# A change to a kernel

A Trainium2 kernel in raw Bass. Each change is traced through the code before it is run; then its result is given, and at the end why.

## The inputs

The reference program's inputs, by name, type and shape:

~~~text
L0_attn_h: float32 [2, 1024, 512]
L0_attn_Wq_c: float32 [512, 128]
L0_attn_Wq_up: float32 [128, 2048]
L0_attn_Wk: float32 [512, 128]
L0_attn_Wv: float32 [512, 128]
L0_attn_W_comp: float32 [8192, 128]
L0_attn_q_norm_w: float32 [128]
L0_attn_k_norm_w: float32 [128]
L0_attn_sink: float32 [16]
L0_attn_Wg: float32 [4, 512, 512]
L0_attn_Wo: float32 [2048, 512]
L0_ffn_wq_gate: int32 [1408, 512]
L0_ffn_s_gate: float32 [1408]
L0_ffn_wq_up: int32 [1408, 512]
L0_ffn_s_up: float32 [1408]
L0_ffn_wq_down: int32 [512, 1408]
L0_ffn_s_down: float32 [512]
L0_c: float32 [2, 512]
L0_wmod: float32 [512, 3072]
~~~

## The kernel

This version passes the check below. Parts that the changes do not touch are left out, as marked.

~~~python
from collections import namedtuple
from contextlib import ExitStack
import concourse.bass as bass
from concourse import mybir
F32 = mybir.dt.float32
F32R = mybir.dt.float32r
U32 = mybir.dt.uint32
I32 = mybir.dt.int32
ALU = mybir.AluOpType
ACT = mybir.ActivationFunctionType
AX = mybir.AxisListType
P = 128
BATCH, SEQ, C = 2, 1024, 512
KC = C // P
TILES = BATCH * SEQ // P
TPB = SEQ // P
CHUNK = 4
CHUNKS = TILES // CHUNK
W = CHUNK * P
H, D, M = 16, 128, 16
HALF = 32
NB = SEQ // M
HG = 4
# ... lines 24 to 30 left out
HB = HID // P
EARLY = 5
AHEAD_WEIGHTS = 2
# ... lines 34 to 42 left out
R = P // 2
K_LOW, K_TAKE, K_INSIDE, K_CMASK = 0, R, 2 * R, 2 * R + 2 * P
SLIDE = NB - NB // TPB
K_PERSIST = K_CMASK + HG * (NB + SLIDE)
# ... lines 47 to 51 left out
def token_rows(x, tile, half):
    first = tile * P + half * R
    rows = x[bass.ds(first, R), :] if not isinstance(tile, int) else x[first:first + R, :]
    return rows.rearrange("(n m) c -> m n c", m=M)
def half_rows(half):
    return slice(half * R, (half + 1) * R)
def build_program(nc, x_in, W_qkv, Wq_up, W_comp, q_w, k_w, sink, W_go,
                  wq_blocks, s_blocks, s_down, cond, wmod, table, out):
    with ExitStack() as whole:
        def sb(scope, name, shape, dt=F32):
            return scope.enter_context(nc.sbuf_tensor(name, shape, dt))
        banks = whole.enter_context(nc.psum_tensor("banks", [P, 8, 512], F32))
        bank = [banks[:, i] for i in range(8)]
        x_mid = nc.dram_tensor("x_mid", [TILES * P, C], F32, kind="Internal").ap()
        dram = lambda name, shape: nc.dram_tensor(name, shape, F32, kind="Internal").ap()
        q_parts = dram("q_parts", [TILES, P, 2, P])
        k_parts = dram("k_parts", [P, 2, BATCH * (TPB + 1) * P])
        v_parts = dram("v_parts", [BATCH * (TPB + 1) * P, 2, P]), dram("v_steps", [TILES * P, 2, P])
# ... lines 70 to 72 left out
        x_tok = x_in.rearrange("b t c -> (b t) c")
        out_tok = out.rearrange("b t c -> (b t) c")
        identity = sb(whole, "identity", [P, P])
        ident = identity[:]
        arena = sb(whole, "arena", [P, 2 * EARLY * C])
# ... lines 78 to 83 left out
        row = sb(whole, "row", [P, BATCH, C])
# ... lines 85 to 88 left out
        for name in ("stat", "var", "rs", "z_done", "tr_mm"):
            norm[name] = whole.enter_context(nc.semaphore("g_" + name))
# ... lines 91 to 96 left out
            norm["hT"] = (sb(after, "hT_even", [P, 2, KC, W], F32R), late_hT)
        w_in = [whole.enter_context(nc.semaphore(f"w_in{h}")) for h in range(AHEAD_WEIGHTS)]
        norm["h_hi"], norm["h_lo"] = (whole.enter_context(nc.semaphore(n)) for n in ("g_h_hi", "g_h_lo"))
        hi_early = whole.enter_context(nc.semaphore("hi_early"))
        mid_out = [whole.enter_context(nc.semaphore(f"mid_out{slot}")) for slot in range(2)]
        with ExitStack() as attn:
            kons = sb(attn, "kons", [P, K_PERSIST])
# ... lines 104 to 106 left out
            with ExitStack() as first:
                own = projection_buffers(sb, first)
            fold = sb(attn, "fold", [P, H, 2, C], F32R)
            wup = sb(attn, "wup", [P, 2, H * D], F32R)
            ga = sb(attn, "ga", [P, BATCH, C])
            with ExitStack() as folding:
                go_raw = sb(folding, "go_raw", [P, 4, 2 * C])
                go = sb(folding, "go", [P, 4, 2, 2 * C], F32R)
                raw_up = sb(folding, "raw_up", [P, H * D])
            with ExitStack() as scope:
                buffers = attention_buffers(sb, scope)
                sem = semaphores(nc, scope)
                front, units = front_programs(
                    sem, banks, bank, own, x_tok, W_qkv, W_comp, W_go, Wq_up, q_w, k_w, sink, cond, wmod, s_down, table, kons,
                    ident, csil, arena, q_parts, k_parts, v_parts, ck_parts, ckq_parts, sinkb, sink_e, fold, ga, wup, modT2,
                    row, norm["z"], go_raw, go, raw_up)
                attention = attention_programs(
                    sem, buffers, units, banks, bank, x_tok, x_mid, q_parts, k_parts, v_parts, ck_parts, ckq_parts, table,
# ... lines 125 to 147 left out
        with ExitStack() as scope:
            sb(scope, "feed_forward", [P, 2 * HB * WB + 2 * 2 * KC * W + W + 4 * W])
            ffn_block(nc, scope, sb, bank, x_mid, out_tok, ident, arena, xs_ffn, xs_in, wq_words, sg, row,
                      modT2, inexact, norm, w_hi, w_lo, w_in, hi_early, mid_out, gus)
Programs = namedtuple("Programs", "sync scalar vector gpsimd tensor")
Units = namedtuple("Units", "load_rest stored late_in rope_in sink_steps up_lo go_lo f_lo sd_done unit high low")
def semaphores(nc, scope, prefix=""):
# ... lines 155 to 159 left out
    def sem(name):
        made.append(nc.alloc_semaphore(prefix + name))
        return made[-1]
    return sem
# ... lines 164 to 170 stand in the diff
UNIT_BANK = (2, 3, 6, 7)
UNIT_FREE = (7, 8, 11, 12)
KV = 2 * D
def projection_buffers(sb, scope):
# ... lines 175 to 185 stand in the diff
        kr=([P, CHUNK], F32), kw_col=([P, 1], F32), qw_col=([P, 1], F32), kqw=([P, 1], F32), kw_row=([P, D], F32),
# ... lines 187 to 226 stand in the diff
        "go_hi", "go_lo", "f_mm", "f_hi", "f_lo", "cols_mm", "gate_mm", "gate_step", "row_step",
        "rows_done", "cols_done"))
    up_hi, up_lo, kqw_done, ckq_hi, ckq_lo = map(sem, ("up_hi", "up_lo", "kqw_done", "ckq_hi", "ckq_lo"))
    keys4 = banks[:, 5:7].rearrange("p b (t n) -> p (b t) n", n=KV)[:, :, 0:D]
    values4 = banks[:, 5:7].rearrange("p b (t n) -> p (b t) n", n=KV)[:, :, D:KV]
# ... lines 232 to 255 stand in the diff
                         W_comp[:, piece * PER_PIECE * KC:(piece + 1) * PER_PIECE * KC]).then_inc(comp_in[piece], 16)
        for b in range(BATCH):
# ... lines 258 to 292 stand in the diff
        repeat_rows(act, csil, silu_rows, rows_done)
        act.dma_start(ident, table[:, K_IDENT:K_IDENT + P]).then_inc(table_in, 16)
        act.dma_start(qw_col[:], q_w.rearrange("(p a) -> p a", a=1)).then_inc(small_in, 16)
        act.dma_start(kw_col[:], k_w.rearrange("(p a) -> p a", a=1)).then_inc(small_in, 16)
# ... lines 297 to 352 stand in the diff
        def fold_high(g):
            act.wait_ge(f_mm, 4 * (g + 1))
            if g == 0:
                act.wait_ge(comp_mm, 1)
            for f in range(HG):
# ... lines 358 to 402 stand in the diff
        act.activation(ck_sq[:], bank[1][:, 0:P], ACT.Square, accum_out=cs1[:, 0:1]).then_inc(ck_act, 1)
        act.wait_ge(ck_pe, 2)
        act.activation(ckT[:], bank[2][:, 0:P], ACT.Copy).then_inc(ck_act, 1)
        act.activation(ckq[:, :, 0], bank[2][:, 0:P].rearrange("p (b n) -> p b n", b=BATCH), ACT.Copy,
                       scale=qw_col[:, 0:1]).then_inc(ckq_hi, 1)
        act.wait_ge(ck_act, 3)
        for b in range(BATCH):
            for half in range(2):
                last = act.activation(ck_dup[:, b, half], ckT[:, b * NB:(b + 1) * NB], ACT.Copy)
        last.then_inc(ck_act, 1)
        go_high(4)
# ... lines 414 to 416 left out
        for n in range(5, STEPS):
            go_high(n)
            if n == 5:
                act.wait_ge(ck_dve, 3)
                act.dma_start(ck_parts.rearrange("b p a n -> p b a n"), ck_pad[:].bitcast(F32)
                              ).then_inc(zero_stored, 16)
                act.wait_ge(ckq_lo, 1)
                act.dma_start(ckq_parts.rearrange("b p a n -> p b a n"), ckq[:].bitcast(F32)).then_inc(zero_stored, 16)
            if n % 4 == 3:
                fold_high(n // 4 - 1)
    def vector(dve):
        dve.memset(zeros[:].bitcast(F32), 0.0).then_inc(zeroed, 1)
# ... lines 429 to 471 stand in the diff
        dve.tensor_tensor(kqw[:], kw_col[:], qw_col[:], ALU.mult).then_inc(kqw_done, 1)
        dve.tensor_scalar(sink_e[:], sinkb[:], SINK_LIMIT, None, ALU.min).then_inc(sink_steps, 1)
        def go_low(n):
            dve.wait_ge(go_hi, n + 1)
            dve.tensor_tensor(go[:, n % 4, 1], go_raw[:, n % 4], go[:, n % 4, 0].bitcast(F32), ALU.subtract).then_inc(go_lo, 1)
        def fold_low(g):
            for f in range(HG):
# ... lines 479 to 504 stand in the diff
        last.then_inc(sd_done, 1)
        dve.wait_ge(ck_pool, 2)
        dve.tensor_scalar(ck_nd[:], bank[1][:, 0:P], cs1[:, 1:2], None, ALU.mult).then_inc(ck_dve, 1)
        dve.wait_ge(ck_dve, 1)
        dve.tensor_tensor(ck_nd[:], ck_nd[:], kw_row[:], ALU.mult).then_inc(ck_dve, 1)
        dve.wait_ge(ckq_hi, 1)
        dve.scalar_tensor_tensor(ckq[:, :, 1], bank[2][:, 0:P].rearrange("p (b n) -> p b n", b=BATCH), qw_col[:, 0:1],
                                 ckq[:, :, 0].bitcast(F32), ALU.mult, ALU.subtract).then_inc(ckq_lo, 1)
        go_low(4)
        dve.wait_ge(ck_act, 5)
        dve.tensor_tensor(ck_pad[:, :, 1], bank[3][:, 0:BATCH * P].rearrange("p (b n) -> p b n", b=BATCH),
                          ck_pad[:, :, 0].bitcast(F32), ALU.subtract).then_inc(ck_dve, 1)
        for n in range(5, STEPS):
            go_low(n)
            if n % 4 == 3:
                fold_low(n // 4 - 1)
    def gpsimd(pool):
        pool.wait_ge(zeroed, 3)
        def inverse_deviation(c):
            pool.wait_ge(var_done, CHUNK * (c + 1))
            if c:
                pool.wait_ge(z_done, CHUNK * c)
            pool.tensor_scalar(rstd[:, :, 0], meanvar[:, :, 1], 1.0, LN_EPS, ALU.mult, ALU.add).then_inc(rstd_done, 1)
# ... lines 528 to 544 stand in the diff
            x = kn[:, c % 2]
            pool.tensor_tensor(ropa[:], x[:, :, 0:2 * HALF], rope[:, :, 0:2 * HALF], ALU.mult).then_inc(k_rope1, 1)
            pool.tensor_tensor(ropb[:, :, 0:HALF], x[:, :, HALF:2 * HALF],
                               rope[:, :, 2 * HALF:3 * HALF], ALU.mult).then_inc(k_rope1, 1)
# ... lines 549 to 562 stand in the diff
        pool.tensor_tensor(cs1[:, 1:2], cs1[:, 1:2], minus_half[:, 0:1], ALU.pow).then_inc(ck_pool, 1)
    def tensor(pe):
        def transpose(c):
            pe.wait_ge(z_done, CHUNK * (c + 1))
            if c:
# ... lines 568 to 575 stand in the diff
            else:
                pe.wait_ge(q_lo, c)
            for k in range(KC):
                pe.wait_ge(h_done, KC * c + k + 1)
                last = pe.matmul(bank[4][:], raw_qc[:, k], hT[:, k, c * CHUNK:(c + 1) * CHUNK].rearrange("p t n -> p (t n)"),
                                 start=(k == 0), stop=(k == KC - 1))
            last.then_inc(qc_mm, 1)
        def key_value(c):
            if c:
                pe.wait_ge(k_scaled, c)
                pe.wait_ge(v_copied, c)
            for t in range(CHUNK):
                for k in range(KC):
                    last = pe.matmul(bank[5 + t // 2][:, (t % 2) * KV:(t % 2 + 1) * KV], hT[:, k, c * CHUNK + t], raw_kv[:, k],
                                     start=(k == 0), stop=(k == KC - 1))
            last.then_inc(kv_mm, 1)
        def key(c):
            pe.wait_ge(k_rope, c + 1)
            if c:
                pe.wait_ge(k_lo, c)
            for t in range(CHUNK):
                last = pe.transpose(bank[7][:, t * P:(t + 1) * P], kn[:, c % 2, t], ident)
            last.then_inc(kT_mm, 1)
        def columns(place, section):
            for q in range(KC):
                n = KC * place + q
                for k in range(KC):
                    last = pe.matmul(bank[1][:, 2 * n:2 * n + 2], section[:, k, q * P:(q + 1) * P], csil[:, k],
                                     start=(k == 0), stop=(k == KC - 1))
            return last
# ... lines 606 to 614 left out
        for n in range(WARM):
            pe.matmul(bank[7][:, 0:2 * P], zeros[:, 0], zeros[:].rearrange("p a n -> p (a n)"), start=True, stop=True)
        pe.wait_ge(csil_done, 1)
        pe.wait_ge(shift_in, 16)
        wide_columns(bank[5], first_two[:, 0])
        pe.wait_ge(scale_in, 16)
        wide_columns(bank[6], first_two[:, 1]).then_inc(mod_mm, 1)
# ... lines 622 to 636 stand in the diff
            pe.wait_ge(comp_in[m // PER_PIECE], 16)
            for k in range(KC):
                last = pe.matmul(bank[0][:, 0:P].rearrange("p (t n) -> p t n", n=PER), comp_raw[:, m, k],
                                 halves[:, k, :, m * PER:(m + 1) * PER], start=(m == 0 and k == 0), stop=(m == M - 1 and k == KC - 1))
            if m == M - 1:
                last.then_inc(comp_mm, 1)
        def fold_step(n):
            g, i = n // 4, n % 4
            pe.wait_ge(go_lo, n + 1)
            if n == 0:
                pe.wait_ge(k_scaled, CHUNKS)
                pe.wait_ge(v_copied, CHUNKS)
                pe.wait_ge(k_lo, CHUNKS)
                pe.wait_ge(gate_out, 2)
            for f in range(HG):
# ... lines 652 to 656 left out
                for u, (a, b) in enumerate(((0, 0), (0, 1), (1, 0))):
                    last = pe.matmul(bank[fold_bank(g) + f][:], go[:, n % 4, a, f * P:(f + 1) * P], go[:, n % 4, b, C:2 * C],
                                     start=(i == 0 and u == 0), stop=(i == 3 and u == 2))
            last.then_inc(f_mm, 1)
        def gate_rows(n, arrived, count):
            pe.wait_ge(arrived, count)
# ... lines 663 to 682 stand in the diff
        pe.transpose(bank[1][:, 0:P], ck_raw[:], ident).then_inc(ck_pe, 1)
        fold_step(1)
        pe.wait_ge(ck_dve, 2)
        pe.transpose(bank[2][:, 0:P], ck_nd[:], ident).then_inc(ck_pe, 1)
        fold_step(2)
        pe.wait_ge(ck_act, 4)
        for b in range(BATCH):
            last = pe.transpose(bank[3][:, b * P:(b + 1) * P], ck_dup[:, b].rearrange("p h n -> p (h n)"), ident)
# ... lines 691 to 702 left out
    def unit_high(act, f):
        act.wait_ge(unit_mm, f + 1)
        act.activation(fold[:, H - HG + f, 0], bank[UNIT_BANK[f]][:], ACT.Copy).then_inc(f_hi, 1)
# ... lines 706 to 717 left out
        last = act.activation(silu_rows[:, :, b * SHARE:(b + 1) * SHARE], csil[:, :, b:b + 1].broadcast_to([P, KC, SHARE]),
                              ACT.Copy)
    last.then_inc(done, 1)
def gate_steps(dve, products, sign, mag, gate, step):
    dve.tensor_scalar(sign, products, 0.0, 2.0, ALU.is_ge, ALU.mult).then_inc(step, 1)
    dve.tensor_scalar(mag, products, -1.0, None, ALU.mult).then_inc(step, 1)
    dve.wait_ge(step, 2)
    dve.tensor_scalar(sign, sign, -1.0, None, ALU.add).then_inc(step, 1)
    dve.scalar_tensor_tensor(mag, products, 0.25, mag, ALU.max, ALU.max).then_inc(step, 1)
    dve.wait_ge(step, 4)
    for b in range(BATCH):
        own = slice(b * SHARE, (b + 1) * SHARE)
        for share in range(BATCH):
            dve.tensor_tensor(gate[share * SHARE:(share + 1) * SHARE, b], sign[own], mag[own], ALU.mult).then_inc(step, 1)
    dve.wait_ge(step, 4 + BATCH * BATCH)
# ... lines 733 to 749 left out
    for part in (over_raw, over_go, over_up, opening):
# ... lines 751 to 753 left out
def attention_programs(sem, buffers, units, banks, bank, x_tok, x_mid, q_parts, k_parts, v_parts, ck_parts, ckq_parts, table, kons,
# ... lines 755 to 758 left out
     v_st, ss, rq, exponent, epsilon, qn, ropb, qT) = (buffers[n] for n in (
         "logits cs prob ws wr cmx csm crs squares_w flag ones pp both aoT y_t x_t pc q_st rope_st k_st v_st "
         "ss rq exponent epsilon qn ropb2 qT").split())
# ... lines 762 to 770 left out
    s = {n: sem("a_" + n) for n in names}
    Q, T, O, Y = bank[4:8]
    T_COMP, T_PROBS = bank[2:4]
    S = banks[:, 0:2].rearrange("p b (u n) -> p (b u) n", n=KEYS)
# ... lines 775 to 827 left out
    def tensor(pe):
# ... lines 829 to 835 left out
        def query(g):
            if opening(g, 0):
                units.unit(pe, 0)
                pe.wait_ge(units.up_lo, 1)
                pe.wait_ge(units.f_lo, 2 * HG + 1)
            if opening(g, 3):
                units.unit(pe, 3)
            wait(pe, f"q_in{g.tile_slot}", g.loaded())
            wait(pe, "q_sc", g.n(1))
            cols = slice(g.j * WG, (g.j + 1) * WG)
            three(Q[:], [((q_st[:, g.tile_slot, 0], q_st[:, g.tile_slot, 1]), (wup[:, 0, cols], wup[:, 1, cols]))]
                  ).then_inc(s["q_mm"], 1)
            for c, f in ((0, 1), (1, 2)):
                if opening(g, c):
                    units.unit(pe, f)
# ... lines 851 to 952 left out
    def scalar(act):
        def out_high(g):
            wait(act, "cv_mm", g.n())
            wait(act, "wp_mm", g.n(2))
            act.activation(by_head(aoT[:, g.slot, 0]), by_unit(O[:]), ACT.Copy).then_inc(s["ao_hi"], 1)
# ... lines 958 to 1030 left out
    def vector(dve):
# ... lines 1032 to 1034 left out
        def compressed_logits(g):
            wait(dve, "sc_mm", g.n())
            wait(dve, "c_sub", g.n(4))
            first = SLIDE if g.starts_batch else NB - g.blocks
# ... lines 1039 to 1139 left out
            dve.tensor_tensor(norm["hT"][0][:, 1, k], full[k % 2], norm["hT"][0][:, 0, k].bitcast(F32), ALU.subtract
                              ).then_inc(norm["h_lo"], 1)
# ... lines 1142 to 1214 left out
            pool.tensor_scalar(norm["rstd"][:], norm["meanvar"][:, :, 1], 1.0, LN_EPS, ALU.mult, ALU.add).then_inc(norm["rs"], 1)
            pool.wait_ge(norm["rs"], 1)
            pool.tensor_tensor(norm["rstd"][:], norm["rstd"][:], norm["minus_half"][:], ALU.pow).then_inc(norm["rs"], 1)
        steps(pool, (3, masked_high), (0, square_sum), (0, rsqrt), (2, compressed_less_max), (5, add_tile),
              (2, over_sum_last), (0, rotate), (2, compressed_over_sum), (0, rotate_rest), after={1: first_deviation})
    def sync(sp):
# ... lines 1221 to 1254 left out
        def load_x(t, slot):
            for half in range(2):
                sp.dma_start(x_t[half_rows(half), slot], token_rows(x_tok, t, half)).then_inc(s[f"x_in{slot}"], 16)
# ... lines 1258 to 1302 left out
def ffn_block(nc, scope, sb, bank, x_mid, out_tok, ident, arena, xs, x_in, wq_words, sg, row, modT, inexact,
              norm, w_hi, w_lo, w_in, hi_early, mid_out, gus):
    sem = semaphores(nc, scope, "g_")
# ... lines 1306 to 1308 left out
    z, stats, meanvar, rstd, minus_half, minus_zero = (norm[n] for n in (
        "z", "stats", "meanvar", "rstd", "minus_half", "minus_zero"))
    stat, var, rs, z_done, tr_mm = (norm[n] for n in ("stat", "var", "rs", "z_done", "tr_mm"))
    hfull, hT = norm["hfull"], norm["hT"]
# ... lines 1313 to 1315 left out
    w_in = w_in + [sem(f"w_in{h}") for h in range(AHEAD_WEIGHTS, HB)]
# ... lines 1317 to 1327 left out
        for slot in range(2):
# ... lines 1329 to 1348 left out
        for slot in range(2):
# ... lines 1350 to 1377 left out
        def transpose(c, k):
            pe.wait_ge(z_done, CHUNK * (c + 1))
            for t in range(CHUNK):
                last = pe.transpose(channel_bank(c, k)[:, t * P:(t + 1) * P], z[:, t, k * P:(k + 1) * P], ident)
            last.then_inc(tr_mm, 1)
# ... lines 1383 to 1417 left out
    def _(act):
        def channels(c, k):
            n, b = KC * c + k, c // (CHUNKS // BATCH)
            act.wait_ge(tr_mm, n + 1)
            if c >= 2:
                act.wait_ge(gu_mm, HB * (c - 1))
            if n:
                act.wait_ge(h_lo, n)
            act.activation(hT[c % 2][:, 0, k], channel_bank(c, k)[:], ACT.Identity, scale=modT[:, KC + k, b:b + 1],
                           bias=modT[:, k, b:b + 1]).then_inc(h_hi, 1)
            act.activation(hfull[:], channel_bank(c, k)[:], ACT.Identity, scale=modT[:, KC + k, b:b + 1],
                           bias=modT[:, k, b:b + 1]).then_inc(h_hi, 1)
# ... lines 1430 to 1433 left out
        for c in range(CHUNKS):
            for h in range(HB):
# ... lines 1436 to 1441 left out
                act.activation(gu[:, n % 2], GU[2 * (n % 2)][:], ACT.Silu,
                               scale=sg[:, 0, h:h + 1]).then_inc(silued, 1)
# ... lines 1444 to 1450 left out
    def _(dve):
# ... lines 1452 to 1469 left out
        def normal(c, tiles):
            dve.wait_ge(rs, 2 * (c + 1))
            if c:
                dve.wait_ge(tr_mm, KC * c)
            for t in tiles:
                if c >= 1:
                    dve.wait_ge(y2, CHUNK * (c - 1))
                dve.tensor_scalar(z[:, t], xs[:, c % 2, t], meanvar[:, t, 0:1], rstd[:, t:t + 1],
                                  ALU.subtract, ALU.mult).then_inc(z_done, 1)
# ... lines 1479 to 1612 left out
~~~

## The check

Each version is built for the chip and then run in the instruction-level simulator with its race detector on. The run must end, and the outputs must be finite and agree with the reference within bounds. A version can fail by a data race, a semaphore race, a deadlock, NaN or inf, wrong values, a read of memory that it has not written, or a refusal by the build. The simulator fills memory that was never written with NaN and refuses most reads of bytes that still belong to an earlier tile.

## Change 1, to the kernel above

~~~diff
--- before.py
+++ after.py
@@ -164,7 +164,6 @@
 WARM = 32
 PIECES_COMP = 4
 PER_PIECE = M // PIECES_COMP
-LAST_KEY = 4
 SHARE = P // BATCH
 STEPS = 16
 GATE_BANK = (4, 3)
@@ -175,11 +174,13 @@
     under_fold = dict(hT=([P, KC, TILES, P], F32), comp_raw=([P, M, KC, D], F32))
     under_wup = dict(raw_qkv=([P, KC, P + KV], F32), ksq=([P, CHUNK, D], F32), kn=([P, 2, CHUNK, D], F32),
                      rope_all=([P, TPB * P], F32))
-    under_ga = dict(q_out=([P, CHUNK, 2, P], F32R))
-    beside_go = dict(gap=([P, 4 * 2 * C + 2 * 2 * 2 * C], F32), mod_cols=([P, 2, KC, C], F32))
-    under_raw_up = dict(v_out=([P, CHUNK, 2, 2, P], F32R))
+    q_half, v_half, k_half = ([P, CHUNK, 2, P], F32R), ([P, CHUNK, 2, 2, P], F32R), ([P, 2, CHUNK, P], F32R)
+    under_ga = dict(q_even=q_half)
+    under_go_raw = dict(x_late=([P, 2, CHUNK, C], F32))
+    under_go = dict(gap=([P, 2 * 2 * 2 * C], F32), q_odd=q_half, v_odd=v_half, k_odd=k_half)
+    under_raw_up = dict(v_even=v_half)
     beyond = dict(
-        k_out=([P, 2, CHUNK, P], F32R), v32=([P, BATCH * (TPB + 1), P], F32), v_less=([P, CHUNK, P], F32),
+        k_even=k_half, v32=([P, BATCH * (TPB + 1), P], F32), v_less=([P, CHUNK, P], F32),
         zeros=([P, 2, P], F32R), ropa=([P, CHUNK, 2 * HALF], F32), ropb=([P, CHUNK, 2 * HALF], F32), sdrow=([P, C], F32),
         ccol=([P, KC, BATCH], F32), modT=([P, 2 * KC, BATCH], F32), stats=([P, CHUNK, 6], F32),
         meanvar=([P, CHUNK, 2], F32), rstd=([P, CHUNK, 1], F32), minus_half=([P, CHUNK], F32), kss=([P, CHUNK], F32),
@@ -187,40 +188,43 @@
         ck_raw=([P, P], F32), ck_sq=([P, P], F32), ck_nd=([P, D], F32), ck_dup=([P, BATCH, 2, NB], F32), cs1=([P, 2], F32),
         ck_pad=([P, BATCH, 2, P], F32R), ckT=([P, BATCH * NB], F32), ckq=([P, BATCH, 2, NB], F32R))
     made = {}
-    for part in (under_fold, under_wup, under_ga, beside_go, under_raw_up, beyond):
+    for part in (under_fold, under_wup, under_ga, under_go_raw, under_go, under_raw_up, beyond):
         for name, (shape, dt) in part.items():
             made[name] = sb(scope, name, shape, dt)
     return made
 def front_programs(sem, banks, bank, own, x_tok, W_qkv, W_comp, W_go, Wq_up, q_w, k_w, sink, cond, wmod,
                    s_down, table, kons, ident, csil, arena, q_parts, k_parts, v_parts, ck_parts, ckq_parts,
                    sinkb, sink_e, fold, ga, wup, modT2, row, rows4, go_raw, go, raw_up):
-    (hT, comp_raw, raw_qkv, ksq, kn, rope_all, q_out, v_out, k_out, v32, v_less, zeros, ropa, ropb, sdrow,
+    (hT, comp_raw, raw_qkv, ksq, kn, rope_all, x_late, v32, v_less, zeros, ropa, ropb, sdrow,
      ccol, modT, stats, meanvar, rstd, minus_half, kss, kr, kw_col, qw_col, kqw, kw_row, ck_raw, ck_sq, ck_nd, ck_dup,
      cs1, ck_pad, ckT, ckq) = (own[n] for n in (
-         "hT comp_raw raw_qkv ksq kn rope_all q_out v_out k_out v32 v_less zeros ropa ropb sdrow ccol "
+         "hT comp_raw raw_qkv ksq kn rope_all x_late v32 v_less zeros ropa ropb sdrow ccol "
          "modT stats meanvar rstd minus_half kss kr kw_col qw_col kqw kw_row ck_raw ck_sq ck_nd ck_dup cs1 "
          "ck_pad ckT ckq").split())
     first_two = comp_raw[:, M // 2:].rearrange("p m k d -> p (m k d)").rearrange("p (n k c) -> p n k c", n=2, k=KC)
     raw_qc, raw_kv = raw_qkv[:, :, 0:P], raw_qkv[:, :, P:]
     TWO = 2 * KC * C
-    xs = arena[:, 0:TWO].rearrange("p (s t c) -> p s t c", s=2, t=CHUNK)
+    x_soon = arena[:, 0:TWO].rearrange("p (s t c) -> p s t c", s=2, t=CHUNK)
+    xs = x_soon[:, 0], x_soon[:, 1], x_late[:, 0], x_late[:, 1]
     silu_rows = arena[:, TWO:TWO + KC * P].rearrange("p (k n) -> p k n", k=KC)
     mod_two = arena[:, 0:TWO].rearrange("p (n k c) -> p n k c", n=2, k=KC)
-    mod_cols = own["mod_cols"]
+    q_out, v_out, k_out = ((own[name + "_even"], own[name + "_odd"]) for name in "qvk")
     gates, sign, mag = rows4[:, 0:2], rows4[:, 2], rows4[:, 3]
     table_in, rope_in, mod_in, w_in, small_in, late_in = map(sem, (
         "table_in", "rope_in", "mod_in", "w_in", "small_in", "late_in"))
-    x_even, x_odd = sem("x_even"), sem("x_odd")
+    x_in = [sem(f"x_in{c}") for c in range(CHUNKS)]
     comp_in = [sem(f"comp_in{r}") for r in range(PIECES_COMP)]
     ring_in = [sem(f"ring_in{r}") for r in range(4)]
-    shift_in, scale_in, cols_in = map(sem, ("shift_in", "scale_in", "cols_in"))
+    shift_in, scale_in = map(sem, ("shift_in", "scale_in"))
+    cols_in = [sem(f"cols_in{n}") for n in range(2)]
     zeroed, csil_done, mod_mm, mod_done = map(sem, ("zeroed", "csil_done", "mod_mm", "mod_done"))
     sink_steps, stats_done, var_done, rstd_done, z_done, hT_mm, h_done = map(sem, (
         "sink_steps", "stats_done", "var_done", "rstd_done", "z_done", "hT_mm", "h_done"))
     qc_mm, kv_mm, v_copied, k_sq, k_sum, k_rs, k_scaled, k_rope1, k_rope, kT_mm = map(sem, (
         "qc_mm", "kv_mm", "v_copied", "k_sq", "k_sum", "k_rs", "k_scaled", "k_rope1", "k_rope", "kT_mm"))
-    q_hi, q_lo, k_hi, k_lo, v_hi, v_lo, v_diff, v_dhi, v_dlo, q_stored, v_stored, k_stored, zero_stored = map(sem, (
-        "q_hi", "q_lo", "k_hi", "k_lo", "v_hi", "v_lo", "v_diff", "v_dhi", "v_dlo", "q_stored", "v_stored", "k_stored", "zero_stored"))
+    q_hi, q_lo, k_hi, k_lo, v_hi, v_lo, v_diff, v_dhi, v_dlo, zero_stored = map(sem, (
+        "q_hi", "q_lo", "k_hi", "k_lo", "v_hi", "v_lo", "v_diff", "v_dhi", "v_dlo", "zero_stored"))
+    q_stored, v_stored, k_stored = ([sem(f"{name}_stored{slot}") for slot in range(2)] for name in "qvk")
     gate_out, unit_mm, sd_done = map(sem, ("gate_out", "unit_mm", "sd_done"))
     comp_mm, ck_act, ck_pe, ck_dve, ck_pool = map(sem, ("comp_mm", "ck_act", "ck_pe", "ck_dve", "ck_pool"))
     go_hi, go_lo, f_mm, f_hi, f_lo, cols_mm, gate_mm, gate_step, row_step, rows_done, cols_done = map(sem, (
@@ -232,24 +236,19 @@
     def load_go(sp, n):
         if n >= 4:
             sp.wait_ge(go_lo, n - 3)
+        else:
+            sp.wait_ge(hT_mm, KC * (3 + n // 2))
         sp.dma_start(go_raw[:, n % 4], W_go[:, n]).then_inc(ring_in[n % 4], 16)
     def load_rest(sp):
         for n in range(STEPS - HG, STEPS):
             load_go(sp, n)
     def stored(sp):
         sp.wait_ge(zero_stored, 16 * (2 * BATCH + 2))
-        sp.wait_ge(q_stored, 16 * CHUNKS)
-        sp.wait_ge(v_stored, 2 * 16 * CHUNKS)
-        sp.wait_ge(k_stored, 16 * CHUNKS)
+        for slot in range(2):
+            sp.wait_ge(q_stored[slot], 16 * CHUNKS // 2)
+            sp.wait_ge(v_stored[slot], 2 * 16 * CHUNKS // 2)
+            sp.wait_ge(k_stored[slot], 16 * CHUNKS // 2)
     def sync(sp):
-        def load_x(c):
-            slot = c % 2
-            if c >= 2:
-                sp.wait_ge(hT_mm, c - 1)
-            for t in range(CHUNK):
-                for half in range(2 if c else 1):
-                    sp.dma_start(xs[half_rows(half), slot, t], token_rows(x_tok, c * CHUNK + t, half)
-                                 ).then_inc((x_even, x_odd)[slot], 16)
         def load_comp(piece):
             at = slice(piece * PER_PIECE, (piece + 1) * PER_PIECE)
             sp.dma_start(comp_raw[:, at].rearrange("p m k d -> p (m k) d"),
@@ -258,35 +257,36 @@
             sp.dma_start(ccol[:, :, b], cond[b].rearrange("(k p) -> p k", p=P), allow_slow_non_contiguous=True
                          ).then_inc(mod_in, 16)
         sp.dma_start(first_two[:, 0], wmod[:, 0]).then_inc(shift_in, 16)
-        load_x(0)
+        load_x(sp, 0, 0)
         sp.dma_start(first_two[:, 1], wmod[:, 1]).then_inc(scale_in, 16)
         sp.dma_start(raw_qkv[:], W_qkv).then_inc(w_in, 16)
-        load_x(1)
+        for c in range(1, CHUNKS):
+            load_x(sp, c, 0)
         for piece in range(PIECES_COMP // 2):
             load_comp(piece)
-        load_x(2)
         sp.wait_ge(mod_mm, 1)
         for piece in range(PIECES_COMP // 2, PIECES_COMP):
             load_comp(piece)
-        load_x(3)
+        sp.wait_ge(hT_mm, KC * 2)
+        sp.dma_start(mod_two[:, 0], wmod[:, 2]).then_inc(w_in, 16)
+        sp.dma_start(mod_two[:, 1], wmod[:, 5]).then_inc(mod_in, 16)
         for n in range(4):
             load_go(sp, n)
-        for n in range(2):
-            sp.dma_start(mod_cols[:, n], wmod[:, 3 + n]).then_inc(cols_in, 16)
-        sp.wait_ge(hT_mm, CHUNKS - 1)
-        sp.dma_start(mod_two[:, 0], wmod[:, 2]).then_inc(w_in, 16)
-        sp.wait_ge(hT_mm, CHUNKS)
-        sp.dma_start(mod_two[:, 1], wmod[:, 5]).then_inc(mod_in, 16)
         sp.dma_start(sdrow[:], s_down.partition_broadcast(P)).then_inc(small_in, 16)
         for n in range(4, 6):
             load_go(sp, n)
-        sp.wait_ge(v_stored, 2 * 16 * CHUNKS)
+        sp.wait_ge(v_stored[0], 2 * 16 * CHUNKS // 2)
         sp.dma_start(raw_up[:], Wq_up).then_inc(late_in, 16)
+        for n in range(2):
+            sp.wait_ge(gate_mm, n + 1)
+            sp.dma_start(mod_two[:, n], wmod[:, 3 + n]).then_inc(cols_in[n], 16)
         for n in range(6, STEPS - HG):
             load_go(sp, n)
+    def load_x(queue, c, half):
+        for t in range(CHUNK):
+            queue.dma_start(xs[c][half_rows(half), t], token_rows(x_tok, c * CHUNK + t, half)).then_inc(x_in[c], 16)
     def scalar(act):
-        for t in range(CHUNK):
-            act.dma_start(xs[half_rows(1), 0, t], token_rows(x_tok, t, 1)).then_inc(x_even, 16)
+        load_x(act, 0, 1)
         act.wait_ge(mod_in, 16 * BATCH)
         act.activation(csil[:], ccol[:], ACT.Silu).then_inc(csil_done, 1)
         act.wait_ge(csil_done, 1)
@@ -297,56 +297,63 @@
         act.dma_start(kw_row[:], k_w.partition_broadcast(P)).then_inc(small_in, 16)
         for h in range(2):
             act.dma_start(sinkb[half_rows(h)], sink[h].partition_broadcast(R)).then_inc(small_in, 16)
+        for c in range(1, CHUNKS):
+            load_x(act, c, 1)
         act.wait_ge(mod_mm, 1)
         act.activation(modT[:, 0:KC], wide_column(bank[5]), ACT.Copy).then_inc(mod_done, 1)
         act.activation(modT[:, KC:2 * KC], wide_column(bank[6]), ACT.Identity, bias=1.0).then_inc(mod_done, 1)
         act.wait_ge(mod_done, 2)
         def channels(c, b):
-            act.wait_ge(hT_mm, c + 1)
             for k in range(KC):
+                act.wait_ge(hT_mm, KC * c + k + 1)
                 act.activation(hT[:, k, c * CHUNK:(c + 1) * CHUNK].rearrange("p t n -> p (t n)"), bank[k][:], ACT.Identity,
                                scale=modT[:, KC + k, b:b + 1], bias=modT[:, k, b:b + 1]).then_inc(h_done, 1)
-        def query_key_value(c, b):
+        def query(c):
+            slot = c % 2
             act.wait_ge(qc_mm, c + 1)
-            if c:
-                act.wait_ge(q_stored, 16 * c)
-            act.activation(q_out[:, :, 0], bank[4][:].rearrange("p (t n) -> p t n", t=CHUNK), ACT.Copy).then_inc(q_hi, 1)
+            if c >= 2:
+                act.wait_ge(q_stored[slot], 16 * (c // 2))
+            act.activation(q_out[slot][:, :, 0], bank[4][:].rearrange("p (t n) -> p t n", t=CHUNK), ACT.Copy).then_inc(q_hi, 1)
+            act.wait_ge(q_lo, c + 1)
+            act.dma_start(q_parts[c * CHUNK:(c + 1) * CHUNK].rearrange("t p a n -> p t a n"), q_out[slot][:].bitcast(F32)
+                          ).then_inc(q_stored[slot], 16)
+        def key_value(c, b):
             act.wait_ge(kv_mm, c + 1)
             if c:
                 act.wait_ge(k_sum, c)
             act.activation(ksq[:], keys4, ACT.Square).then_inc(k_sq, 1)
             act.activation(v32[:, c * CHUNK + b + 1:(c + 1) * CHUNK + b + 1], values4, ACT.Copy).then_inc(v_copied, 1)
-            store_query(c)
+        def value_parts(c, b):
+            slot = c % 2
             act.wait_ge(v_copied, c + 1)
-            if c:
-                act.wait_ge(v_stored, 2 * 16 * c)
-            act.activation(v_out[:, :, 0, 0], v32[:, c * CHUNK + b + 1:(c + 1) * CHUNK + b + 1], ACT.Copy).then_inc(v_hi, 1)
+            if c >= 2:
+                act.wait_ge(v_stored[slot], 2 * 16 * (c // 2))
+            act.activation(v_out[slot][:, :, 0, 0], v32[:, c * CHUNK + b + 1:(c + 1) * CHUNK + b + 1], ACT.Copy).then_inc(v_hi, 1)
             act.wait_ge(v_diff, c + 1)
-            act.activation(v_out[:, :, 1, 0], v_less[:], ACT.Copy).then_inc(v_dhi, 1)
-        def store_query(c):
-            act.wait_ge(q_lo, c + 1)
-            act.dma_start(q_parts[c * CHUNK:(c + 1) * CHUNK].rearrange("t p a n -> p t a n"), q_out[:].bitcast(F32)
-                          ).then_inc(q_stored, 16)
+            act.activation(v_out[slot][:, :, 1, 0], v_less[:], ACT.Copy).then_inc(v_dhi, 1)
         def store_value(c):
             act.wait_ge(v_dlo, c + 1)
             act.wait_ge(v_lo, c + 1)
             for kind, first in enumerate((c * CHUNK + c // (CHUNKS // BATCH) + 1, c * CHUNK)):
                 act.dma_start(v_parts[kind][first * P:(first + CHUNK) * P].rearrange("(t p) b n -> p t (b n)", p=P),
-                              v_out[:, :, kind].rearrange("p t b n -> p t (b n)").bitcast(F32)).then_inc(v_stored, 16)
+                              v_out[c % 2][:, :, kind].rearrange("p t b n -> p t (b n)").bitcast(F32)).then_inc(v_stored[c % 2], 16)
+        def key(c):
+            slot = c % 2
+            act.wait_ge(kT_mm, c + 1)
+            if c >= 2:
+                act.wait_ge(k_stored[slot], 16 * (c // 2))
+            act.activation(k_out[slot][:, 0], bank[7][:].rearrange("p (t n) -> p t n", t=CHUNK),
+                           ACT.Copy, scale=kqw[:, 0:1]).then_inc(k_hi, 1)
         def store_key(c, b):
             act.wait_ge(k_lo, c + 1)
             act.dma_start(k_parts[:, :, (c * CHUNK + b + 1) * P:((c + 1) * CHUNK + b + 1) * P],
-                          k_out[:].rearrange("p a t n -> p a (t n)").bitcast(F32)).then_inc(k_stored, 16)
-        def key(c):
-            act.wait_ge(kT_mm, c + 1)
-            if c:
-                act.wait_ge(k_stored, 16 * c)
-            act.activation(k_out[:, 0], bank[7][:].rearrange("p (t n) -> p t n", t=CHUNK),
-                           ACT.Copy, scale=kqw[:, 0:1]).then_inc(k_hi, 1)
+                          k_out[c % 2][:].rearrange("p a t n -> p a (t n)").bitcast(F32)).then_inc(k_stored[c % 2], 16)
         def go_high(n):
             act.wait_ge(ring_in[n % 4], 16 * (n // 4) + 16)
             if n == 2:
-                act.wait_ge(cols_mm, 2)
+                act.wait_ge(q_stored[1], 16 * CHUNKS // 2)
+                act.wait_ge(v_stored[1], 2 * 16 * CHUNKS // 2)
+                act.wait_ge(k_stored[1], 16 * CHUNKS // 2)
             if n >= 4:
                 act.wait_ge(f_mm, n - 3)
             act.activation(go[:, n % 4, 0], go_raw[:, n % 4], ACT.Copy).then_inc(go_hi, 1)
@@ -358,45 +365,48 @@
                 act.activation(fold[:, g * HG + f, 0], bank[fold_bank(g) + f][:], ACT.Copy).then_inc(f_hi, 1)
         act.wait_ge(kqw_done, 1)
         act.wait_ge(zeroed, 2)
-        for i in range(CHUNKS + 1):
-            if i < CHUNKS:
-                channels(i, i // (CHUNKS // BATCH))
-            if i == 0:
+        batch = lambda c: c // (CHUNKS // BATCH)
+        for c in range(CHUNKS):
+            channels(c, batch(c))
+            if c == 0:
                 act.dma_start(rope_all[:], table[:, K_ROPE:K_ROPE + TPB * P]).then_inc(rope_in, 16)
-                act.dma_start(kons[:], table[:, 0:K_PERSIST]).then_inc(rope_in, 16)
-                for b in range(BATCH):
-                    first = b * (TPB + 1) * P
-                    act.dma_start(k_parts[:, :, first:first + P], zeros[:].bitcast(F32)).then_inc(zero_stored, 16)
-                    act.dma_start(v_parts[0][first:first + P], zeros[:].bitcast(F32)).then_inc(zero_stored, 16)
                 act.wait_ge(sink_steps, 1)
                 act.activation(sink_e[:], sink_e[:], ACT.Exp).then_inc(sink_steps, 1)
-            if i >= 1:
-                query_key_value(i - 1, (i - 1) // (CHUNKS // BATCH))
-            if i >= 2:
-                key(i - 2)
-            if i >= 1:
-                store_value(i - 1)
-            if i >= 2:
-                store_key(i - 2, (i - 2) // (CHUNKS // BATCH))
-            if i == CHUNKS - 1:
-                go_high(0)
-                go_high(1)
+            if c >= 1:
+                value_parts(c - 1, batch(c - 1))
+                store_value(c - 1)
+            if c >= 2:
+                key(c - 2)
+                store_key(c - 2, batch(c - 2))
+            query(c)
+            key_value(c, batch(c))
+        go_high(0)
+        value_parts(CHUNKS - 1, BATCH - 1)
+        store_value(CHUNKS - 1)
+        key(CHUNKS - 2)
+        store_key(CHUNKS - 2, BATCH - 1)
+        act.dma_start(kons[:], table[:, 0:K_PERSIST]).then_inc(rope_in, 16)
+        for b in range(BATCH):
+            first = b * (TPB + 1) * P
+            act.dma_start(k_parts[:, :, first:first + P], zeros[:].bitcast(F32)).then_inc(zero_stored, 16)
+            act.dma_start(v_parts[0][first:first + P], zeros[:].bitcast(F32)).then_inc(zero_stored, 16)
         def gate_row(n):
             act.wait_ge(gate_mm, n + 1)
             act.activation(gates[:, n], bank[GATE_BANK[n]][:], ACT.Copy).then_inc(gate_out, 1)
+        go_high(1)
+        gate_row(0)
+        key(CHUNKS - 1)
+        store_key(CHUNKS - 1, BATCH - 1)
+        gate_row(1)
+        act.wait_ge(late_in, 16)
+        act.activation(wup[:, 0], raw_up[:], ACT.Copy).then_inc(up_hi, 1)
+        go_high(2)
+        go_high(3)
         act.wait_ge(cols_mm, 2)
         act.activation(modT2[:, 0:KC], bank[1][:, 0:2 * KC].rearrange("p (k b) -> p k b", b=BATCH), ACT.Copy
                        ).then_inc(cols_done, 1)
         act.activation(modT2[:, KC:2 * KC], bank[1][:, 2 * KC:4 * KC].rearrange("p (k b) -> p k b", b=BATCH),
                        ACT.Identity, bias=1.0).then_inc(cols_done, 1)
-        go_high(2)
-        go_high(3)
-        gate_row(0)
-        key(CHUNKS - 1)
-        store_key(CHUNKS - 1, BATCH - 1)
-        act.wait_ge(late_in, 16)
-        act.activation(wup[:, 0], raw_up[:], ACT.Copy).then_inc(up_hi, 1)
-        gate_row(1)
         act.wait_ge(comp_mm, 1)
         act.activation(ck_raw[:], bank[0][:, 0:P], ACT.Copy).then_inc(ck_act, 1)
         act.wait_ge(ck_pe, 1)
@@ -429,43 +439,44 @@
         dve.memset(v32[:, 0:BATCH * (TPB + 1):TPB + 1], 0.0).then_inc(zeroed, 1)
         dve.memset(minus_half[:], -0.5).then_inc(zeroed, 1)
         def normal(c):
-            slot = c % 2
-            dve.wait_ge((x_even, x_odd)[slot], 2 * 16 * CHUNK * (c // 2 + 1))
+            dve.wait_ge(x_in[c], 2 * 16 * CHUNK)
             if c:
                 dve.wait_ge(rstd_done, 2 * c)
             for t in range(CHUNK):
-                dve.bn_stats(stats[:, t], xs[:, slot, t]).then_inc(stats_done, 1)
+                dve.bn_stats(stats[:, t], xs[c][:, t]).then_inc(stats_done, 1)
             for t in range(CHUNK):
                 dve.wait_ge(stats_done, CHUNK * c + t + 1)
                 dve.bn_aggr(meanvar[:, t], stats[:, t]).then_inc(var_done, 1)
             dve.wait_ge(var_done, CHUNK * (c + 1))
             dve.wait_ge(rstd_done, 2 * (c + 1))
             for t in range(CHUNK):
-                dve.tensor_scalar(xs[:, slot, t], xs[:, slot, t], meanvar[:, t, 0:1], rstd[:, t, 0:1],
+                dve.tensor_scalar(xs[c][:, t], xs[c][:, t], meanvar[:, t, 0:1], rstd[:, t, 0:1],
                                   ALU.subtract, ALU.mult).then_inc(z_done, 1)
-        def query_key_value(c, b):
+        def query_key(c):
             dve.wait_ge(q_hi, c + 1)
-            dve.tensor_tensor(q_out[:, :, 1], bank[4][:].rearrange("p (t n) -> p t n", t=CHUNK),
-                              q_out[:, :, 0].bitcast(F32), ALU.subtract).then_inc(q_lo, 1)
+            dve.tensor_tensor(q_out[c % 2][:, :, 1], bank[4][:].rearrange("p (t n) -> p t n", t=CHUNK),
+                              q_out[c % 2][:, :, 0].bitcast(F32), ALU.subtract).then_inc(q_lo, 1)
             dve.wait_ge(k_sq, c + 1)
             if c:
                 dve.wait_ge(k_rs, 2 * c)
             dve.tensor_reduce(kss[:], ksq[:], AX.X, ALU.add).then_inc(k_sum, 1)
-            dve.wait_ge(v_hi, c + 1)
-            dve.tensor_tensor(v_out[:, :, 0, 1], v32[:, c * CHUNK + b + 1:(c + 1) * CHUNK + b + 1],
-                              v_out[:, :, 0, 0].bitcast(F32), ALU.subtract).then_inc(v_lo, 1)
             dve.wait_ge(k_rs, 2 * (c + 1))
+            dve.wait_ge(v_copied, c + 1)
             if c >= 2:
                 dve.wait_ge(kT_mm, c - 1)
             dve.tensor_tensor(kn[:, c % 2], keys4, kr[:].unsqueeze(2).broadcast_to([P, CHUNK, D]),
                               ALU.mult).then_inc(k_scaled, 1)
+        def value(c, b):
+            dve.wait_ge(v_hi, c + 1)
+            dve.tensor_tensor(v_out[c % 2][:, :, 0, 1], v32[:, c * CHUNK + b + 1:(c + 1) * CHUNK + b + 1],
+                              v_out[c % 2][:, :, 0, 0].bitcast(F32), ALU.subtract).then_inc(v_lo, 1)
             dve.wait_ge(v_dhi, c + 1)
-            dve.tensor_tensor(v_out[:, :, 1, 1], v_less[:], v_out[:, :, 1, 0].bitcast(F32),
+            dve.tensor_tensor(v_out[c % 2][:, :, 1, 1], v_less[:], v_out[c % 2][:, :, 1, 0].bitcast(F32),
                               ALU.subtract).then_inc(v_dlo, 1)
         def key(c):
             dve.wait_ge(k_hi, c + 1)
-            dve.scalar_tensor_tensor(k_out[:, 1], bank[7][:].rearrange("p (t n) -> p t n", t=CHUNK), kqw[:, 0:1],
-                                     k_out[:, 0].bitcast(F32), ALU.mult, ALU.subtract).then_inc(k_lo, 1)
+            dve.scalar_tensor_tensor(k_out[c % 2][:, 1], bank[7][:].rearrange("p (t n) -> p t n", t=CHUNK), kqw[:, 0:1],
+                                     k_out[c % 2][:, 0].bitcast(F32), ALU.mult, ALU.subtract).then_inc(k_lo, 1)
         dve.wait_ge(zeroed, 3)
         normal(0)
         dve.wait_ge(small_in, 16 * 5)
@@ -479,26 +490,31 @@
                 dve.wait_ge(f_hi, HG * g + f + 1)
                 dve.tensor_tensor(fold[:, g * HG + f, 1], bank[fold_bank(g) + f][:], fold[:, g * HG + f, 0].bitcast(F32),
                                   ALU.subtract).then_inc(f_lo, 1)
-        for i in range(CHUNKS + 1):
-            if i + 1 < CHUNKS:
-                normal(i + 1)
-            if i >= 1:
-                query_key_value(i - 1, (i - 1) // (CHUNKS // BATCH))
-            if i >= 2:
-                key(i - 2)
-            if i == CHUNKS - 1:
-                go_low(0)
-                go_low(1)
+        normal(1)
+        normal(2)
+        query_key(0)
+        normal(3)
+        value(0, 0)
+        for c in range(1, CHUNKS):
+            if c >= 2:
+                key(c - 2)
+            query_key(c)
+            if c < CHUNKS - 1:
+                value(c, c // (CHUNKS // BATCH))
+        go_low(0)
+        value(CHUNKS - 1, BATCH - 1)
+        key(CHUNKS - 2)
+        go_low(1)
+        dve.wait_ge(gate_out, 1)
+        dve.wait_ge(q_stored[0], 16 * CHUNKS // 2)
+        gate_steps(dve, gates[:, 0], sign, mag, ga, gate_step)
+        key(CHUNKS - 1)
+        dve.wait_ge(gate_out, 2)
+        gate_steps(dve, gates[:, 1], sign, mag, row, row_step)
+        dve.wait_ge(up_hi, 1)
+        dve.tensor_tensor(wup[:, 1], raw_up[:], wup[:, 0].bitcast(F32), ALU.subtract).then_inc(up_lo, 1)
         go_low(2)
         go_low(3)
-        dve.wait_ge(gate_out, 1)
-        dve.wait_ge(q_stored, 16 * CHUNKS)
-        gate_steps(dve, gates[:, 0], sign, mag, ga, gate_step)
-        key(CHUNKS - 1)
-        dve.wait_ge(up_hi, 1)
-        dve.tensor_tensor(wup[:, 1], raw_up[:], wup[:, 0].bitcast(F32), ALU.subtract).then_inc(up_lo, 1)
-        dve.wait_ge(gate_out, 2)
-        gate_steps(dve, gates[:, 1], sign, mag, row, row_step)
         dve.wait_ge(small_in, 16 * 6)
         for b in range(BATCH):
             last = dve.tensor_tensor(row[:, b], row[:, b], sdrow[:], ALU.mult)
@@ -528,17 +544,17 @@
             pool.wait_ge(rstd_done, 2 * c + 1)
             pool.tensor_tensor(rstd[:, :, 0], rstd[:, :, 0], minus_half[:], ALU.pow).then_inc(rstd_done, 1)
         def key_value(c, b):
-            pool.wait_ge(v_copied, c + 1)
-            if c:
-                pool.wait_ge(v_dlo, c)
-            pool.tensor_tensor(v_less[:], v32[:, c * CHUNK + b + 1:(c + 1) * CHUNK + b + 1],
-                               v32[:, c * CHUNK + b:(c + 1) * CHUNK + b], ALU.subtract).then_inc(v_diff, 1)
             pool.wait_ge(k_sum, c + 1)
             if c:
                 pool.wait_ge(k_scaled, c)
             pool.tensor_scalar(kr[:], kss[:], 1.0 / D, RMS_EPS, ALU.mult, ALU.add).then_inc(k_rs, 1)
             pool.wait_ge(k_rs, 2 * c + 1)
             pool.tensor_tensor(kr[:], kr[:], minus_half[:], ALU.pow).then_inc(k_rs, 1)
+            pool.wait_ge(v_copied, c + 1)
+            if c:
+                pool.wait_ge(v_dlo, c)
+            pool.tensor_tensor(v_less[:], v32[:, c * CHUNK + b + 1:(c + 1) * CHUNK + b + 1],
+                               v32[:, c * CHUNK + b:(c + 1) * CHUNK + b], ALU.subtract).then_inc(v_diff, 1)
             pool.wait_ge(k_scaled, c + 1)
             tile0 = (c % (TPB // CHUNK)) * CHUNK
             rope = rope_all[:, tile0 * P:(tile0 + CHUNK) * P].rearrange("p (t n) -> p t n", n=P)
@@ -549,14 +565,13 @@
             pool.tensor_tensor(ropb[:, :, HALF:], x[:, :, 0:HALF], rope[:, :, 3 * HALF:], ALU.mult).then_inc(k_rope1, 1)
             pool.wait_ge(k_rope1, 3 * c + 3)
             pool.tensor_tensor(x[:, :, 0:2 * HALF], ropa[:], ropb[:], ALU.add).then_inc(k_rope, 1)
-        inverse_deviation(0)
-        for i in range(CHUNKS + 1):
-            if i + 1 < CHUNKS:
-                inverse_deviation(i + 1)
-            if i == 1:
-                pool.wait_ge(rope_in, 32)
-            if i >= 1:
-                key_value(i - 1, (i - 1) // (CHUNKS // BATCH))
+        for c in range(CHUNKS - 1):
+            inverse_deviation(c)
+        pool.wait_ge(rope_in, 16)
+        for c in range(CHUNKS):
+            key_value(c, c // (CHUNKS // BATCH))
+            if c == 0:
+                inverse_deviation(CHUNKS - 1)
         pool.wait_ge(ck_act, 2)
         pool.tensor_scalar(cs1[:, 1:2], cs1[:, 0:1], 1.0 / D, RMS_EPS, ALU.mult, ALU.add).then_inc(ck_pool, 1)
         pool.wait_ge(ck_pool, 1)
@@ -568,8 +583,8 @@
                 pe.wait_ge(h_done, KC * c)
             for k in range(KC):
                 for t in range(CHUNK):
-                    last = pe.transpose(bank[k][:, t * P:(t + 1) * P], xs[:, c % 2, t, k * P:(k + 1) * P], ident)
-            last.then_inc(hT_mm, 1)
+                    last = pe.transpose(bank[k][:, t * P:(t + 1) * P], xs[c][:, t, k * P:(k + 1) * P], ident)
+                last.then_inc(hT_mm, 1)
         def query(c):
             if c == 0:
                 pe.wait_ge(w_in, 16)
@@ -622,15 +637,13 @@
         pe.wait_ge(table_in, 16)
         transpose(0)
         query(0)
-        transpose(1)
         pe.wait_ge(mod_done, 2)
         key_value(0)
-        for i in range(2, CHUNKS + 1):
-            if i < CHUNKS:
-                transpose(i)
-            query(i - 1)
-            key_value(i - 1)
-            key(i - 2)
+        for c in range(1, CHUNKS):
+            transpose(c)
+            query(c)
+            key_value(c)
+            key(c - 1)
         PER = R // M
         halves = hT[:].rearrange("p k t (h n) -> p k (t h) n", h=2)
         def comp(m):
@@ -663,20 +676,20 @@
             for k in range(KC):
                 last = pe.matmul(bank[GATE_BANK[n]][:], silu_rows[:, k], mod_two[:, n, k], start=(k == 0), stop=(k == KC - 1))
             last.then_inc(gate_mm, 1)
-        pe.wait_ge(h_done, KC * CHUNKS)
-        pe.wait_ge(cols_in, 2 * 16)
-        for n in range(2):
-            columns(n, mod_cols[:, n]).then_inc(cols_mm, 1)
         pe.wait_ge(rows_done, 1)
         for m in range(M):
             comp(m)
-            if m == LAST_KEY - 1:
+            if m == 3:
                 pe.wait_ge(q_lo, CHUNKS)
                 gate_rows(0, w_in, 32)
-            elif m == LAST_KEY:
+            elif m == 7:
+                gate_rows(1, mod_in, 16 * BATCH + 16)
                 key(CHUNKS - 1)
-            elif m == M - 5:
-                gate_rows(1, mod_in, 16 * BATCH + 16)
+            elif m == 11:
+                pe.wait_ge(cols_in[0], 16)
+                columns(0, mod_two[:, 0]).then_inc(cols_mm, 1)
+        pe.wait_ge(cols_in[1], 16)
+        columns(1, mod_two[:, 1]).then_inc(cols_mm, 1)
         fold_step(0)
         pe.wait_ge(ck_act, 1)
         pe.wait_ge(cols_done, 2)
~~~

### Trace

1. Inventory, in diff order.
 - `LAST_KEY` goes.
 - Buffers: `q_out`/`v_out`/`k_out` become even/odd pairs; `x_late` lies under `go_raw`; the odd halves and a smaller `gap` lie under `go`; `mod_cols` goes.
 - Semaphores: `x_in[c]`, `cols_in[n]` and `*_stored[slot]` replace shared ones.
 - `load_go` gains waits on `hT_mm`, now counted per k.
 - SP: `wmod[:, 3+n]` goes into `mod_two[:, n]` after `gate_mm`. ACT loads the second x halves.
 - ACT, DVE, Pool and PE loops are reordered. The `kons` and zero stores move later, Pool's `rope_in` wait drops to 16, and PE spreads gates and columns among the comp steps.

2. Overlays, in floats per partition. `go_raw` is 4·1024 = 4096 and `x_late` is 2·4·512 = 4096. `go` is 8192: `gap` is 4096 (go slots 0 and 1), then q 1024 + v 2048 + k 1024 = 4096 (slots 2 and 3). `raw_up` is 2048, as is `v_even`; `ga` is 1024, as is `q_even`. The old 8192 + 4096 equals the new total, so nothing shifts and space does not grow. The unpack `for name in "qvk"` matches `q_out, v_out, k_out`.

3. Can `load_go` hit x data still in use? n = 0,1 wait `hT_mm` 4·3 = 12, so chunk 2 has left `x_late[:, 0]` (2048 floats, exactly `go_raw` slots 0 and 1). n = 2,3 wait 16, chunk 3. `mod_two` covers arena chunks 0 and 1 and waits 8. Each count follows four transposes per bank, and the Trainium skill's TensorE page states that matmuls complete in program order. Closed.

4. Can `go_high(2)` overwrite odd halves still being stored? Slot 1 receives chunks 1 and 3: q 2·16 = 32, v 2·2·16 = 64, k 32. The waits `16 * CHUNKS // 2` = 32 and `2 * 16 * CHUNKS // 2` = 64 match, and `go_high(3)` follows. `go_high(0)` and `(1)` write only `gap`. `raw_up` waits `v_stored[0]` at 64, and `ga` waits `q_stored[0]` at 32. Closed.

5. Slot reuse. Chunk 2 waits q 16·1, v 32·1 and k 16·1; chunk 3 likewise on slot 1. Each slot has one chunk in flight, and v's two DMAs are only waited for together, so the partial-count hazard that the Trainium skill's DMA page warns of does not arise. DVE's low parts follow `q_hi`, `v_hi`, `v_dhi` and `k_hi`, which follow those waits.

6. Are other shared DMA counts ambiguous? `x_in[c]` gets 8·16 = 128 from two queues and is waited at the full 128.
 - `rope_in` at 16: could `kons` fill that count? ACT issues `kons` after `key(CHUNKS - 2)`, which waits `kT_mm` 3, which needs PE `key(2)`, which needs `k_rope` 3, which Pool raises after its rope wait. Ordered.
 - `w_in` 16 in `query(0)`: the second load waits `hT_mm` 8, raised after it.
 - `mod_in` 32 precedes `csil_done`, hence all transposes.
 - `small_in` 80: `sdrow` comes after `load_go(3)` at `hT_mm` 16, which requires ACT channels, which begin after `kqw_done`, issued by DVE after that wait.
 Closed.

7. First trips for deadlock. Pool runs deviations 0, 1, 2; the last needs `var_done` 12 and `z_done` 8, both from DVE normals 1 and 2, before `query_key(0)`. ACT channels(0) need `hT_mm` 1 to 4, then rope is issued, then `query(0)` needs `qc_mm` 1 and `q_lo` 1. DVE `query_key(0)` supplies `q_lo` first, then waits `k_sq` 1 from ACT `key_value(0)`. Pool gives `k_rs` 2 before its v work; DVE scales; Pool ropes, then deviation 3 waits `var_done` 16 from `normal(3)`, which waits `rstd_done` 6 before its stats and 8 afterwards. `value(0)` needs `v_hi` 1, given by ACT after channels(1), fed by PE `transpose(1)` (`h_done` 4, `z_done` 8). It flows.

8. Middle trip c = 2. PE `transpose(2)`: `z_done` 12, `h_done` 8. ACT: channels, `value_parts(1)`, `store_value(1)`, `key(0)` with `kT_mm` 1, `store_key(0)` with `k_lo` 1. DVE does `value(1)`, then `key(0)`, then `query_key(2)`, the same order. PE `key(1)` waits `k_rope` 2 and `k_lo` 1. Pool's second v step waits `v_dlo` 1, from `value(0)`. No cycle.

9. Last trip and tail. ACT `go_high(0)` needs only `ring_in[0]`; `value_parts(3)`, `key(2)`. DVE: `go_low(0)`, `value(3)`, `key(2)`, `go_low(1)`, matching. PE runs gate 0 at m = 3 (`q_lo` 4, `w_in` 32), gate 1 then `key(3)` at m = 7 (`mod_in` 48, `k_lo` 3). ACT reads gate 0, key 3, gate 1. SP passes go 4 and 5 (`go_lo` 1 and 2), `raw_up`, then `gate_mm` 1 and 2 with the column loads. ACT `late_in` needs only those; `go_high(2)`, `(3)` precede `cols_mm` 2. PE columns need `cols_in`, and `fold_step(0)` needs `go_lo` 1, `gate_out` 2 and `k_lo` 4. All are produced without it.

10. PSUM banks. Does DVE read banks 5 and 6 while ACT does? `query_key` gained `dve.wait_ge(v_copied, c + 1)`, after both ACT reads, replacing the order that `v_hi` gave. PE reuse waits `k_scaled` and `v_copied`. Bank 4 is free after `q_lo` 4; bank 3 after `h_done` 16, waited for in `query(3)`. Columns use bank 1, also freed there; comp keeps bank 0, so interleaved start flags touch other banks. The ck transpose into bank 1 keeps `cols_done` 2.

11. `mod_two` reuse: the column loads wait `gate_mm` n+1, so the gate reads are finished; the columns read after their own `cols_in[n]`.

12. `wup` covers `raw_qkv` + `ksq` = 2048, then `kn` + `rope_all` = 2048. ACT writes it after `kT_mm` 4, past the PE, DVE and Pool reads; DVE follows `up_hi`. Closed.

13. `kons` now arrives without Pool waiting 32. `Units` hands `rope_in` to the attention programs, whose wait lines are left out; this stays open but shows no fault. Arena reuse after the later columns also rests on left-out lines, though PE folds follow the columns.

14. The riskiest access is `load_go` into `x_late`, closed by `sp.wait_ge(hT_mm, KC * (3 + n // 2))`. No printed line yields a fault; the forecast is a pass, with doubt left on the unseen `rope_in` and arena waits.

Verdict before the run: it passes the check (chance of passing: 80 in 100).

### Result

The version passed the check. It also gave the right result on a Trainium2 chip.

## Why change 1 passed

A near version failed with a data race:

~~~text
PsumBankConflict: PSUM bank conflict (core 0): DVE READ(banks) and the earlier Activation READ(banks) both use PSUM bank 5, partitions 0-31, and nothing orders them: the earlier instruction is Activation instruction #37 and engine DVE is only synchronized with Activation instructions through #36.
Prior Instruction I-482 : ACT Activation out=[dt.float32@v32_set+128:[[2304, 128], [1, 512]]] in=[dt.float32@banks_set+2688:[[4096, 128], [256, 4], [1, 128]], 0, 1, 0] func=ActivationFunctionType.Copy  update:S[v_copied]++1
[cut]
~~~

From that version to this one:

~~~diff
--- before.py
+++ after.py
@@ -462,4 +462,5 @@
             dve.tensor_reduce(kss[:], ksq[:], AX.X, ALU.add).then_inc(k_sum, 1)
             dve.wait_ge(k_rs, 2 * (c + 1))
+            dve.wait_ge(v_copied, c + 1)
             if c >= 2:
                 dve.wait_ge(kT_mm, c - 1)
~~~

The easiest place to break is DVE's read of `keys4` in `query_key`. `keys4` and `values4` share banks 5 and 6, and ACT reads both: a Square that increments `k_sq`, then a Copy of `values4` that increments `v_copied`.

Before the change, two things ordered that Copy before DVE's multiply into `kn`. DVE waited on `v_hi` first, and Pool waited on `v_copied` before it raised `k_rs`. The change moves the `v_hi` work into `value` and puts Pool's `k_rs` work ahead of its `v_copied` wait. What `k_rs` still implies is only `k_sum` and so `k_sq`, the Square. The added `dve.wait_ge(v_copied, c + 1)` restores the order.

The near version lacks exactly that line. Its message names DVE's READ against ACT's READ in bank 5, with DVE synchronized only through #36. #37 is the Copy with `update:S[v_copied]++1`; #36 is likely the Square.

The deciding rule comes from the message, and the Trainium skill's PSUM page agrees: two engines on one bank and quadrant collide, reads against reads and disjoint columns included. This version passed the simulator and, separately, gave the right result on the chip; no chip run of the near version is shown.

The trace in hindsight. The forecast was right. Step 10 decided it: it asked whether DVE and ACT read banks 5 and 6 together and closed that with `dve.wait_ge(v_copied, c + 1)`. It named `v_hi` as the order replaced; Pool's old `v_copied` wait ahead of `k_rs` was a second one, which it did not mention. 

Step 14 ranked `load_go` into `x_late` as the riskiest access, while the near run shows the `v_copied` wait carrying the case. Steps 13 and 14 left `rope_in` and arena reuse resting on left-out lines; the pass settles both doubts for the checked run.

To carry over. When work is split or reordered so that one engine's PSUM read moves ahead of a wait, list every wait that ordered it, those reached through a third engine included, and check that the remaining ones cover the other engine's last read of that bank, even at disjoint columns.
